# A change to a kernel

A Trainium2 kernel in raw Bass. Each change is traced through the code before it is run; then its result is given, and at the end why.

## The inputs

From the reference program:

~~~python
kernel_name = 'mk_gps_d1_gnn_r8_88e38e'
~~~

The reference program's inputs, by name, type and shape:

~~~text
x: float32 [6250, 256]
src: int32 [200000]
dst: int32 [200000]
L0_gnn_W1: float32 [256, 128]
L0_gnn_b1: float32 [128]
L0_gnn_W2: float32 [128, 1]
L0_gnn_b2: float32 [1]
L0_mix_kln_weight: float32 [8, 1, 32]
L0_mix_kln_bias: float32 [8, 1, 32]
L0_mix_vln_weight: float32 [8, 1, 32]
L0_mix_vln_bias: float32 [8, 1, 32]
L0_ffn_router_w1: float32 [256, 128]
L0_ffn_router_b1: float32 [128]
L0_ffn_router_w2: float32 [128, 6]
L0_ffn_router_b2: float32 [6]
L0_ffn_expert_w1: float32 [6, 256, 256]
L0_ffn_expert_b1: float32 [6, 256]
L0_ffn_expert_w2: float32 [6, 256, 256]
L0_ffn_expert_b2: float32 [6, 256]
L0_ffn_expert_w3: float32 [6, 256, 256]
L0_ffn_expert_b3: float32 [6, 256]
~~~

## The kernel

This version passes the check below. Parts that the changes do not touch are left out, as marked.

~~~python
from contextlib import ExitStack
import numpy as np
import concourse.bass as bass
from concourse import mybir
ALU = mybir.AluOpType
ACT = mybir.ActivationFunctionType
AX = mybir.AxisListType
F32 = mybir.dt.float32
I32 = mybir.dt.int32
U32 = mybir.dt.uint32
P = 128
NODES, DIM = 6250, 256
EDGES = 200000
HID = 128
HEADS = 8
HEAD_DIM = DIM // HEADS
EXPERTS = 6
HALVES = DIM // P
LN_EPS = 1e-5
HEAD_EPS = 1e-5
BLOCKS = -(-NODES // P)
LAST_ROWS = NODES - (BLOCKS - 1) * P
ROW = DIM + 1
LEVELS = 18
# ... lines 25 to 30 stand in the diff
DST_MASK = 2**DST_BITS - 1
BLOCK_SHIFT = DST_BITS + 7
KEY_BASE = 0x38000000
PAD_KEY = float(np.array([KEY_BASE | (BLOCKS * P) << DST_BITS], np.int32).view(np.float32)[0])
CHUNKS = -(-EDGES // P)
GROUP = 11
GROUPS_PER_BLOCK = 3
STEPS_PER_BLOCK = GROUP * GROUPS_PER_BLOCK
STEPS = STEPS_PER_BLOCK * BLOCKS
assert STEPS >= CHUNKS + BLOCKS - 1
# ... lines 41 to 57 left out
    return level not in (TURNED, LEVELS - 1, LEVELS)
# ... lines 59 to 73 left out
def gps_layer(nc, a, out, y_table):
    with ExitStack() as ctx:
        def sb(name, shape, dt=F32):
            return ctx.enter_context(nc.sbuf_tensor(name, shape, dt))
        def sem(name):
            return ctx.enter_context(nc.semaphore(name))
        base = sb("base", [P, BLOCKS, DIM])
# ... lines 81 to 98 left out
        gathered = gath_mem[:, 0:GROUP * ROW].rearrange("p (s n) -> p s n", s=GROUP)
        onehot = sort_mem[:, :].rearrange("p (s n) -> p s n", s=STEPS_PER_BLOCK)
        used = [0]
        def early(n):
            at = used[0]
            used[0] += n
            assert used[0] <= (BLOCKS + 1) * ROW
            return acc_mem[:, at:at + n]
        def slots(t, n=2):
            return t.rearrange("p (s n) -> p s n", s=n)
        xnT = feat_mem[:, :].rearrange("p (h n) -> p h n", h=HALVES)
# ... lines 110 to 121 stand in the diff
        late = [0]
        def after(n):
            at = late[0]
            late[0] += n
            assert late[0] <= HALVES * BLOCKS * P
            return feat_mem[:, at:at + n]
        w1, w2, w3 = (after(EXPERTS * HALVES * DIM).rearrange("p (e h n) -> p e h n", e=EXPERTS, h=HALVES) for _ in range(3))
        x2, xn2, y_acc = after(DIM), after(DIM), after(DIM)
        next_T, this_T = (after(DIM).rearrange("p (h n) -> p h n", h=HALVES) for _ in range(2))
# ... lines 131 to 133 left out
        ident, lane, centre, ones, same_head = (sb(n, [P, P]) for n in ("ident", "lane", "centre", "ones", "same_head"))
        kv = sb("kv", [P, HALVES, P])
        gnn_w1, router_w1 = sb("gnn_w1", [P, HALVES, HID]), sb("router_w1", [P, HALVES, HID])
        gnn_w2, gnn_b1, gnn_b2, router_b1 = (sb(n, [P, 1]) for n in ("gnn_w2", "gnn_b1", "gnn_b2", "router_b1"))
# ... lines 138 to 142 left out
        bound = sb("bound", [P, BLOCKS + 1], I32)
        below = sb("below", [P, 2, BLOCKS + 1])
        cut = acc_mem[:, used[0]:used[0] + (BLOCKS + 1) * (COLS // P)].rearrange("p (b c) -> p b c", b=BLOCKS + 1)
        used[0] += (BLOCKS + 1) * (COLS // P)
        assert used[0] <= (BLOCKS + 1) * ROW
        counts = sb("counts", [BLOCKS, 8])
        chunk_w, neg_block, acc_w = (sb(n, [BLOCKS, P]) for n in ("chunk_w", "neg_block", "acc_w"))
        upto = sb("upto", [BLOCKS, BLOCKS])
        edge_no = sb("edge_no", [P, STEP_TILES])
        last_block, step_limit, late_block = (sb(n, [BLOCKS, 1]) for n in ("last_block", "step_limit", "late_block"))
        late_flag = sb("late_flag", [1, 1], I32)
# ... lines 154 to 160 stand in the diff
        top_f, top_w = sb("top_f", [P, 2]), sb("top_w", [P, 4])
        gate_1, gate_2, gates = (sb(n, [P, EXPERTS]) for n in ("gate_1", "gate_2", "gates"))
        turned = ctx.enter_context(nc.psum_tensor("turned", [P, COLS], F32))
        front = ctx.enter_context(nc.psum_tensor("front", [P, COLS], F32))
        def bank(i):
# ... lines 166 to 176 stand in the diff
        ps_late = turned[0:1, STEPS:STEPS + 1]
        ps_h1, ps_h2 = (bank(n)[:, 0:DIM].rearrange("p (h n) -> p h n", h=HALVES) for n in range(2))
        ps_y = bank(3)[:, 0:DIM]
        ps_x2T = bank(2)[:, 0:DIM].rearrange("p (h n) -> p h n", h=HALVES)
        ps_b3 = bank(2)[:, 0:DIM]
        ps_router = bank(2)[:, DIM:DIM + P]
        ps_l = bank(2)[:, DIM:DIM + EXPERTS]
# ... lines 184 to 192 stand in the diff
            late_ready ffn_step ffn_pass x2_var x2_std x2_norm x2T_ps x2T_ready router_ps router_ready logits_ps logit_max_ready
            exp_ready top_diff_ready top_exp_ready gates_ready gatesT_ps gatesT_ready b3_ps this_ready y_begun
            h1_ps h1_ready h2_ps h2_ready ey_ps ey_added row_stored""".split()
        S = {name: sem(name) for name in names}
# ... lines 197 to 213 stand in the diff
            return t[:, half * HALF:(half + 1) * HALF]
        block = ctx.enter_context(nc.Block())
        @block.sync
        def _(sp):
            sp.dma_start(src_in[0:LOAD_ROWS, :], a["src"].rearrange("(p c) -> p c", p=LOAD_ROWS)).then_inc(S["edges_loaded"], 16)
            sp.dma_start(dst_in[0:LOAD_ROWS, :], a["dst"].rearrange("(p c) -> p c", p=LOAD_ROWS)).then_inc(S["edges_loaded"], 16)
            sp.dma_start(base[:, 0:FULL, :], a["x"][0:FULL * P, :].rearrange("(b p) d -> p b d", p=P)).then_inc(S["x_loaded"], 16)
            sp.wait_ge(S["x_zeroed"], 1)
            sp.dma_start(base[0:LAST_ROWS, FULL, :], a["x"][FULL * P:NODES, :]).then_inc(S["x_loaded"], 16)
            sp.dma_start(gnn_w1[:, :, :], a["L0_gnn_W1"].rearrange("(h p) n -> p h n", p=P)).then_inc(S["small_loaded"], 16)
            sp.dma_start(gnn_b1[:, :], a["L0_gnn_b1"].rearrange("(p o) -> p o", o=1)).then_inc(S["small_loaded"], 16)
# ... lines 225 to 228 left out
            sp.dma_start(router_w2[:, :], a["L0_ffn_router_w2"]).then_inc(S["small_loaded"], 16)
            sp.dma_start(router_b2[:, :], a["L0_ffn_router_b2"].rearrange("(o e) -> o e", o=1)).then_inc(S["small_loaded"], 16)
            sp.dma_start(b3[:, :], a["L0_ffn_expert_b3"]).then_inc(S["small_loaded"], 16)
            with nc.allow_non_contiguous_dma(reason="biases and head weights with the feature on the partition, once"):
                for bias, name in ((b1, "L0_ffn_expert_b1"), (b2, "L0_ffn_expert_b2")):
                    for h in range(HALVES):
                        sp.dma_start(bias[:, :, h], a[name][:, h * P:(h + 1) * P].rearrange("e p -> p e")).then_inc(S["small_loaded"], 16)
                for t, name in ((k_col_w, "kln_weight"), (k_col_b, "kln_bias")):
                    for h in range(HALVES):
                        rows = a["L0_mix_" + name].rearrange("g o c -> (g o c)")[h * P:(h + 1) * P]
                        sp.dma_start(t[:, h:h + 1], rows.rearrange("(p o) -> p o", o=1)).then_inc(S["ln_loaded"], 16)
# ... lines 240 to 252 stand in the diff
            def store_all(first):
                with sp.Fori(0, FULL) as b:
                    sp.wait_ge(S["ey_added"], 1 + EXPERTS * (first + b + 1))
                    sp.dma_start(out[bass.ds(b * P, P), :], y_acc).then_inc(S["row_stored"], 16)
                sp.wait_ge(S["ey_added"], 1 + EXPERTS * (first + BLOCKS))
                sp.dma_start(out[FULL * P:NODES, :], y_acc[0:LAST_ROWS, :]).then_inc(S["row_stored"], 16)
                sp.wait_ge(S["row_stored"], 1 + 16 * (first + BLOCKS))
            store_all(0)
            with sp.If(sp.value_load(late_flag[:, :], min_val=0, max_val=1)):
                store_all(BLOCKS)
        @block.gpsimd
        def _(pool):
# ... lines 265 to 267 left out
            nc.gpsimd.memset(ident[:, :], 0.0).then_inc(S["pool_step"], 1)
# ... lines 269 to 271 left out
            nc.gpsimd.iota(step_limit[:, :], pattern=[[0, 1]], base=STEPS_PER_BLOCK + NORM_AT + 1, channel_multiplier=STEPS_PER_BLOCK,
                           allow_small_or_imprecise_dtypes=True).then_inc(S["pool_step"], 1)
            nc.gpsimd.memset(dst_ahead[:, STEPS:TABLE].bitcast(F32), 0.0).then_inc(S["consts"], 1)
            nc.gpsimd.memset(rel_ahead[:, STEPS:TABLE], 0.0).then_inc(S["consts"], 1)
            nc.gpsimd.memset(ln_eps[:, :], LN_EPS).then_inc(S["consts"], 1)
            nc.gpsimd.memset(ones[:, :], 1.0).then_inc(S["consts"], 1)
            nc.gpsimd.memset(neg_block[:, :], -float(P)).then_inc(S["consts"], 1)
# ... lines 279 to 287 stand in the diff
            nc.gpsimd.iota(edge_no[:, :], pattern=[[P, STEP_TILES]], base=0, channel_multiplier=1,
# ... lines 289 to 295 stand in the diff
                                    pattern=[[1, BLOCKS]], channel_multiplier=-1).then_inc(S["consts"], 1)
            nc.gpsimd.affine_select(out=last_block[:, :], in_=last_block[:, :], compare_op=ALU.not_equal, fill=1.0,
                                    base=-(BLOCKS - 1), pattern=[[0, 1]], channel_multiplier=1).then_inc(S["pool_step"], 1)
# ... lines 299 to 309 stand in the diff
            nc.gpsimd.tensor_tensor(centre[:, :], centre[:, :], ident[:, :], ALU.add).then_inc(S["consts"], 1)
            pool.nop().then_inc(S["zed_ready"], 1)
            pool.wait_ge(S["x_stats_ready"], BLOCKS)
            nc.gpsimd.tensor_scalar(x_bias, x_mean_var[:, :, 1], LN_EPS, None, ALU.add).then_inc(S["pool_step"], 1)
            pool.wait_ge(S["pool_step"], n + 2)
            nc.gpsimd.tensor_tensor(x_rstd, x_bias, minus_half[:, :], ALU.pow).then_inc(S["pool_step"], 1)
            pool.wait_ge(S["pool_step"], n + 3)
            nc.gpsimd.tensor_tensor(x_bias, x_mean_var[:, :, 0], x_rstd, ALU.mult).then_inc(S["pool_step"], 1)
            pool.wait_ge(S["pool_step"], n + 4)
            nc.gpsimd.tensor_scalar(x_bias, x_bias, -1.0, None, ALU.mult).then_inc(S["x_norm"], 1)
# ... lines 320 to 346 stand in the diff
            spread(PAIRS, 1, n)
            n += SPREAD_LINKS * (PAIRS + 1)
            pool.wait_ge(S["gate_ready"], 1)
            nc.gpsimd.tensor_tensor(y_scale, x_rstd, gate, ALU.mult).then_inc(S["y_params"], 1)
            nc.gpsimd.tensor_tensor(y_bias, x_bias, gate, ALU.mult).then_inc(S["y_params"], 1)
            pool.wait_ge(S["ln_loaded"], 16 * N_MIX_LOADS)
            pool.wait_ge(S["z_copied"], 2)
            for h in range(HALVES):
                last = nc.gpsimd.tensor_scalar(diag_sum[:, h, :], ident[:, :], z_sum[:, h:h + 1], None, ALU.mult)
                last.then_inc(S["diag_ready"], 1)
            nc.gpsimd.tensor_tensor(kw_sum, k_col_w, z_sum, ALU.mult).then_inc(S["pool_step"], 1)
            nc.gpsimd.tensor_tensor(kv_a, kv_a, v_row_w, ALU.mult).then_inc(S["pool_step"], 1)
            nc.gpsimd.tensor_scalar(kv_b, v_row_b, float(NODES), None, ALU.mult).then_inc(S["pool_step"], 1)
            pool.wait_ge(S["z_row_ready"], 1)
            nc.gpsimd.tensor_tensor(z_row, z_row, v_row_w, ALU.mult).then_inc(S["pool_step"], 1)
            pool.wait_ge(S["pool_step"], n + 4)
            nc.gpsimd.tensor_tensor(kv_b, kv_b, z_row, ALU.add).then_inc(S["pool_step"], 1)
            pool.wait_ge(S["pool_step"], n + 5)
            for h in range(HALVES):
                nc.gpsimd.tensor_scalar(kv_a[:, h, :], kv_a[:, h, :], k_col_w[:, h:h + 1], None, ALU.mult).then_inc(S["pool_step"], 1)
                nc.gpsimd.tensor_scalar(kv_b[:, h, :], kv_b[:, h, :], k_col_b[:, h:h + 1], None, ALU.mult).then_inc(S["pool_step"], 1)
                nc.gpsimd.tensor_scalar(z_row[:, h, :], v_row_b[:, h, :], kw_sum[:, h:h + 1], None, ALU.mult).then_inc(S["pool_step"], 1)
            pool.wait_ge(S["pool_step"], n + 5 + 3 * HALVES)
            nc.gpsimd.tensor_tensor(kv_a, kv_a, kv_b, ALU.add).then_inc(S["pool_step"], 1)
            pool.wait_ge(S["pool_step"], n + 6 + 3 * HALVES)
            nc.gpsimd.tensor_tensor(kv_a, kv_a, z_row, ALU.add).then_inc(S["pool_step"], 1)
            pool.wait_ge(S["pool_step"], n + 7 + 3 * HALVES)
            nc.gpsimd.tensor_tensor(kv_a, kv_a, same_head[:, :].unsqueeze(1).broadcast_to([P, HALVES, P]),
                                    ALU.mult).then_inc(S["pool_step"], 1)
            pool.wait_ge(S["pool_step"], n + 8 + 3 * HALVES)
            nc.gpsimd.tensor_scalar(kv_a, kv_a, 1.0 / NODES, None, ALU.mult).then_inc(S["pool_step"], 1)
# ... lines 378 to 386 stand in the diff
                for g in range(GROUPS_PER_BLOCK):
                    pool.wait_ge(S["idx_staged"], GROUPS_PER_BLOCK * i + g + 1)
                    for start, end in RUNS:
                        pool.wait_ge(S["sum_ps"], STEPS_PER_BLOCK * i + g * GROUP + end + STEPS_PER_BLOCK - GROUP)
                        pool.nop().then_inc(S["slot_free"], 1)
                        for slot in range(start, end):
                            j = g * GROUP + slot
                            nc.gpsimd.indirect_dma_start(
                                out=gathered[:, slot, :], out_offset=None, in_=y_table,
# ... lines 396 to 403 stand in the diff
            act.wait_ge(S["small_loaded"], 16 * N_SMALL)
            act.wait_ge(S["x_loaded"], 32)
            act.wait_ge(S["x_norm"], 1)
            def norm(u, tiles):
                act.wait_ge(S["xT_ps"], u)
                for s in range(tiles):
                    act.wait_ge(S["x_norm"], 1)
                    nc.scalar.activation(xs[:, s, :], base[:, 2 * u + s, :], ACT.Identity, bias=x_bias[:, bass.ds(2 * u + s, 1)],
                                         scale=x_rstd[:, bass.ds(2 * u + s, 1)]).then_inc(S["xs_ready"], 1)
            def keep_turned(u, tiles):
                act.wait_ge(S["xT_ps"], u + 1)
# ... lines 415 to 466 stand in the diff
                for half in range(2):
                    act.wait_ge(half_turned[half], turns_before(level, bit))
                    if d == HALF:
                        if half == 1:
                            nc.scalar.activation(half_view(into, 1), half_view(turned, 1), ACT.Copy).then_inc(upper_copied[1], 1)
                        else:
                            act.nop().then_inc(upper_copied[0], 1)
# ... lines 474 to 492 stand in the diff
            act.wait_ge(S["steps_ps"], 2)
            act.wait_ge(S["chunk_ready"], 1)
            nc.scalar.activation(step_acc, front[0:1, 0:STEPS], ACT.Copy).then_inc(S["acc_row_ready"], 1)
            act.wait_ge(S["picked_ps"], 1)
            nc.scalar.activation(step_rel, front[:, 0:STEPS], ACT.Copy).then_inc(S["tables_ready"], 1)
            def stage(i, g):
                at = slice(g * GROUP, (g + 1) * GROUP)
                act.wait_ge(S["sum_ps"], STEPS_PER_BLOCK * i + GROUP * (g + 1))
                act.wait_ge(S["tables_ready"], 3)
                nc.scalar.activation(step_idx[:, at], dst_ahead[:, bass.ds(STEPS_PER_BLOCK * i + GROUP * g, GROUP)],
# ... lines 503 to 546 left out
            with nc.scalar.Fori(2, BLOCKS) as i:
# ... lines 548 to 550 left out
            with nc.scalar.If(act.value_load(late_flag[:, :], min_val=0, max_val=1)):
                act_round(None, BLOCKS - 1, False, False, True)
                with nc.scalar.Fori(0, FULL) as b:
                    act_round(None, b + BLOCKS, False, True, True)
# ... lines 555 to 563 stand in the diff
            pe.wait_ge(S["z_zeroed"], 1)
            def turn_rows(u, tiles):
                pe.wait_ge(S["xs_ready"], 2 * u + tiles)
                pe.wait_ge(S["xT_ready"], u)
                for s in range(tiles):
# ... lines 569 to 592 stand in the diff
                    for h in range(HALVES):
                        part = zed[:, s, h * P:(h + 1) * P]
# ... lines 595 to 620 stand in the diff
                    pe.wait_ge(sorted_half[half], instructions_before(level, bit))
# ... lines 622 to 642 stand in the diff
            last.then_inc(S["counts_ps"], 1)
# ... lines 644 to 650 stand in the diff
                    last = nc.tensor.matmul(ps[:, at:to], w[:, :], past_block[:, at:to], start=True, stop=True)
                last.then_inc(S["steps_ps"], 1)
            pe.wait_ge(S["edges_ready"], 2)
# ... lines 654 to 656 left out
            for tile in range(STEP_TILES):
                at, to = tile * P, min(tile * P + P, STEPS)
# ... lines 659 to 678 left out
            def first_layer(n, e):
# ... lines 680 to 683 left out
                for o in range(HALVES):
                    for h in range(HALVES):
                        last = nc.tensor.matmul(ps_h1[:, o, :], w1[:, e, h, o * P:(o + 1) * P], this_T[:, h, :],
                                                start=(h == 0), stop=(h == 1))
                last.then_inc(S["h1_ps"], 1)
            def second_layer(m, e):
                pe.wait_ge(S["h2_ready"], HALVES * m + HALVES)
                pe.wait_ge(S["h1_ready"], HALVES * m + 2 * HALVES)
                for o in range(HALVES):
                    for h in range(HALVES):
                        last = nc.tensor.matmul(ps_h2[:, o, :], w2[:, e, h, o * P:(o + 1) * P], h1_T[:, e % 2, h, :],
                                                start=(h == 0), stop=(h == 1))
                last.then_inc(S["h2_ps"], 1)
            def third_layer(m, e):
                pe.wait_ge(S["ey_added"], m + 1)
                pe.wait_ge(S["h2_ready"], HALVES * m + 2 * HALVES)
                for h in range(HALVES):
                    last = nc.tensor.matmul(ps_y, h2_T[:, e % 2, h, :], w3[:, e, h, :], start=(h == 0), stop=(h == 1))
                last.then_inc(S["ey_ps"], 1)
            def pe_round(i, n, steps, experts, lead):
                for j in range(STEPS_PER_BLOCK):
# ... lines 705 to 718 left out
                    if lead and j == TURN_AT:
                        pe.wait_ge(S["x2_norm"], n + 2)
                        pe.wait_ge(S["y_begun"], n + 1)
                        for h in range(HALVES):
                            last = nc.tensor.transpose(ps_x2T[:, h, :], xn2[:, h * P:(h + 1) * P], ident[:, :])
                        last.then_inc(S["x2T_ps"], 1)
                    if lead and j == ROUTER_AT:
                        pe.wait_ge(S["x2T_ready"], n + 2)
                        for h in range(HALVES):
                            last = nc.tensor.matmul(ps_router, router_w1[:, h, :], next_T[:, h, :], start=(h == 0), stop=(h == 1))
# ... lines 729 to 747 left out
        def _(dve):
# ... lines 749 to 778 left out
            def exchange(level, bit, half):
# ... lines 780 to 804 left out
                for t, op in ((0, ALU.min), (1, ALU.max)):
                    if bit == level - 1:
                        last = nc.vector.scalar_tensor_tensor(o[:, :, t, :], sides[1 - r], -1.0, sides[r], ALU.mult, op)
                    else:
                        last = nc.vector.tensor_tensor(o[:, :, t, :], sides[0], sides[1], op)
# ... lines 810 to 850 left out
            for tile in range(STEP_TILES):
                at, to = tile * P, min(tile * P + P, STEPS)
# ... lines 853 to 870 left out
            def add_sums(i, j):
                at = STEPS_PER_BLOCK * i + j
                place = dve.snap(place_regs[j % GROUP], min_val=0, max_val=BLOCKS * ROW)
                sums = acc_mem[:, bass.ds(place, ROW)]
# ... lines 875 to 877 left out
            def normalise(n, b, steps, piece):
                links = FFN_LINKS * n + piece
# ... lines 880 to 905 left out
            def route(n, j):
                links = FFN_LINKS * n + N_NORM
# ... lines 908 to 984 left out
def kernel(**inputs):
# ... lines 986 to 994 left out
    y_table = nc.dram_tensor("gated_rows", (BLOCKS * P, ROW), F32, kind="Internal").ap()
# ... lines 996 to 998 left out
~~~

## The check

Each version is built for the chip and then run in the instruction-level simulator with its race detector on. The run must end, and the outputs must be finite and agree with the reference within bounds. A version can fail by a data race, a semaphore race, a deadlock, NaN or inf, wrong values, a read of memory that it has not written, or a refusal by the build. The simulator fills memory that was never written with NaN and refuses most reads of bytes that still belong to an earlier tile.

## Change 1, to the kernel above

~~~diff
--- before.py
+++ after.py
@@ -25,6 +25,13 @@
 COLS = 2**LEVELS // P
 HALF = COLS // 2
 TURNED = 7
+FRONT_FIRST = (1, 11)
+FRONT_AT = {8: (11, 14), 9: (14, 17), 10: (17, 20), 11: (20, 22)}
+FRONT_END = 12
+MIX_LEVELS = (15, 16, 17)
+MIX_TILES = 4
+MIX_BATCHES = -(-BLOCKS // MIX_TILES)
+Y_SLOTS = 4
 LOAD_ROWS = 125
 LOAD_COLS = EDGES // LOAD_ROWS
 DST_BITS = 13
@@ -110,12 +117,11 @@
         x_stats = early(6 * BLOCKS).rearrange("p (b n) -> p b n", n=6)
         x_mean_var = early(2 * BLOCKS).rearrange("p (b n) -> p b n", n=2)
         x_rstd, x_bias, gate, y_scale, y_bias = (early(BLOCKS) for _ in range(5))
-        xs, dev, dev2, zed = (slots(early(2 * DIM)) for _ in range(4))
-        xsT = early(2 * DIM).rearrange("p (h n) -> p h n", h=HALVES)
-        mixT = early(DIM).rearrange("p (h n) -> p h n", h=HALVES)
+        xs, dev, zed = (slots(early(2 * DIM)) for _ in range(3))
+        xsT, sqT = (early(2 * DIM).rearrange("p (h n) -> p h n", h=HALVES) for _ in range(2))
         hid = early(2 * P)
-        y_out = slots(early(2 * ROW))
-        dev_sum, dev_r, dev_std = (early(2 * HEADS) for _ in range(3))
+        y_out = slots(early(Y_SLOTS * ROW), Y_SLOTS)
+        std, std_eps, over_std = (early(2 * HEADS) for _ in range(3))
         k_col_w, k_col_b, z_sum, kw_sum = (early(HALVES) for _ in range(4))
         v_row_w, v_row_b, z_row, kv_a, kv_b = (early(DIM).rearrange("p (h n) -> p h n", h=HALVES) for _ in range(5))
         diag_sum = early(DIM).rearrange("p (h n) -> p h n", h=HALVES)
@@ -154,7 +160,8 @@
         ln_eps = sb("ln_eps", [P, 1])
         step_idx = sb("step_idx", [P, STEPS_PER_BLOCK], U32)
         minus_half = sb("minus_half", [P, BLOCKS])
-        half_power, minus_one, over_count, head_eps = (sb(n, [P, 2 * HEADS]) for n in ("half_power", "minus_one", "over_count", "head_eps"))
+        minus_one, head_eps = (sb(n, [P, 2 * HEADS]) for n in ("minus_one", "head_eps"))
+        head_mean = sb("head_mean", [P, P // HEAD_DIM])
         den, stats, mean_var = sb("den", [P, 2]), sb("stats", [P, 6]), sb("mean_var", [P, 2])
         rstd, logit_max, exp_l = sb("rstd", [P, 2]), sb("logit_max", [P, 1]), sb("exp_l", [P, EXPERTS])
         exp_sum, probs, top, top_i = sb("exp_sum", [P, 2]), sb("probs", [P, 8]), sb("top", [P, 8]), sb("top_i", [P, 8], U32)
@@ -166,11 +173,13 @@
             return front[:, i * BANK:(i + 1) * BANK]
         ps_xT = bank(0).rearrange("p (h n) -> p h n", h=HALVES)
         ps_dev = slots(bank(1))
+        ps_devT = bank(1).rearrange("p (h n) -> p h n", h=HALVES)
         ps_hid = bank(2)[:, 0:2 * P]
+        ps_var = bank(2)[:, 2 * P + BLOCKS:2 * P + BLOCKS + 2 * HEADS]
         ps_z = bank(3)[:, 0:HALVES * (P + 1)].rearrange("p (h n) -> p h n", h=HALVES)
         ps_logit = bank(2)[:, 2 * P:2 * P + BLOCKS]
         ps_z_row = bank(0)[:, 0:DIM].rearrange("p (h n) -> p h n", h=HALVES)
-        ps_mix = bank(1)[:, 0:DIM]
+        ps_mix = [front[:, s * MIX_TILES * DIM:(s + 1) * MIX_TILES * DIM].rearrange("p (t n) -> p t n", t=MIX_TILES) for s in range(2)]
         ps_counts = bank(3)[0:BLOCKS, 0:4]
         ps_end = bank(3)[0:BLOCKS, 4:5]
         ps_sum = [turned[:, BANK * i:BANK * i + ROW] for i in range(SUM_BANKS)]
@@ -184,9 +193,9 @@
         ps_gates_T = bank(2)[0:EXPERTS, DIM + P:DIM + 2 * P]
         names = """x_loaded x_zeroed edges_loaded small_loaded ln_loaded consts weights_loaded
             key_step pool_step act_step x_stat x_stats_ready x_norm
-            xs_ready xT_ps xT_ready xT_filed hid_ps hid_ready logit_ps dev_ps dev_ready zed_ready z_summed z_zeroed
-            z_copied diag_ready z_row_ps z_row_ready kv_final gate_ready y_params y_ready
-            mix_staged mix_ps mix_done
+            xs_ready xT_ps xT_ready xT_filed devT_ps square_ready hid_ps hid_ready dev_ps dev_ready var_ps std_ready zed_ready
+            z_summed z_zeroed z_copied diag_ready z_row_ps z_row_ready kv_final gate_ready y_params y_pass y_ready
+            mix_ps mix_done
             fields_ready edges_ready below_ready counts_ps counts_ready ends_ps past_ready steps_ps chunk_ready
             acc_row_ready pick_ready pick_used picked_ps tables_ready acc_zeroed
             idx_staged slot_free onehot_ready sum_ps sum_added
@@ -197,17 +206,14 @@
         sorted_half = [sem("sorted_half0"), sem("sorted_half1")]
         half_turned = [sem("half_turned0"), sem("half_turned1")]
         upper_copied = [sem("upper_copied0"), sem("upper_copied1")]
-        y_stored = [sem("y_stored0"), sem("y_stored1")]
+        y_stored = [sem(f"y_stored{s}") for s in range(Y_SLOTS)]
         rows_in = [sem(f"rows_in{i}") for i in range(GROUP)]
-        N_CONSTS = 20
-        SPREAD_LINKS = 1 + HEAD_DIM.bit_length() - 1 + 4
+        N_CONSTS = 19
+        SPREAD_LINKS = 2
         N_SMALL = 13
         N_MIX_LOADS = 6
         FULL = BLOCKS - 1
         PAIRS = FULL // 2
-        MIX_LEVEL = 11
-        TILES_PER_LEVEL = BLOCKS // (LEVELS - MIX_LEVEL)
-        assert TILES_PER_LEVEL * (LEVELS - MIX_LEVEL) == BLOCKS
         N_NORM, N_ROUTE = 5, 10
         FFN_LINKS = N_NORM + N_ROUTE
         def half_view(t, half):
@@ -240,13 +246,13 @@
             for t, name in ((v_row_w, "vln_weight"), (v_row_b, "vln_bias")):
                 sp.dma_start(t.rearrange("p h n -> p (h n)"),
                              a["L0_mix_" + name].rearrange("g o c -> (g o c)").partition_broadcast(P)).then_inc(S["ln_loaded"], 16)
-            with sp.Fori(0, PAIRS) as i:
-                for s in range(2):
-                    sp.wait_ge(S["y_ready"], 2 * i + s + 1)
-                    sp.dma_start(y_table[bass.ds((2 * i + s) * P, P), :], y_out[:, s, :]).then_inc(y_stored[s], 16)
-            sp.wait_ge(S["y_ready"], BLOCKS)
+            with sp.Fori(0, FULL // Y_SLOTS) as i:
+                for s in range(Y_SLOTS):
+                    sp.wait_ge(S["y_ready"], 2 * (Y_SLOTS * i + s + 1))
+                    sp.dma_start(y_table[bass.ds((Y_SLOTS * i + s) * P, P), :], y_out[:, s, :]).then_inc(y_stored[s], 16)
+            sp.wait_ge(S["y_ready"], 2 * BLOCKS)
             sp.dma_start(y_table[FULL * P:BLOCKS * P, :], y_out[:, 0, :]).then_inc(y_stored[0], 16)
-            sp.wait_ge(S["mix_done"], 1 + BLOCKS)
+            sp.wait_ge(S["mix_done"], MIX_BATCHES)
             for w, name in ((w1, "L0_ffn_expert_w1"), (w2, "L0_ffn_expert_w2"), (w3, "L0_ffn_expert_w3")):
                 for e in range(EXPERTS):
                     sp.dma_start(w[:, e, :, :], a[name][e].rearrange("(h p) n -> p h n", p=P)).then_inc(S["weights_loaded"], 16)
@@ -279,9 +285,8 @@
             nc.gpsimd.memset(acc_w[:, :], float(ROW)).then_inc(S["consts"], 1)
             nc.gpsimd.memset(probs[:, :], -1.0).then_inc(S["consts"], 1)
             nc.gpsimd.memset(minus_half[:, :], -0.5).then_inc(S["consts"], 1)
-            nc.gpsimd.memset(half_power[:, :], 0.5).then_inc(S["consts"], 1)
             nc.gpsimd.memset(minus_one[:, :], -1.0).then_inc(S["consts"], 1)
-            nc.gpsimd.memset(over_count[:, :], 1.0 / (HEAD_DIM - 1)).then_inc(S["consts"], 1)
+            nc.gpsimd.memset(head_mean[:, :], 0.0).then_inc(S["pool_step"], 1)
             nc.gpsimd.memset(head_eps[:, :], HEAD_EPS).then_inc(S["consts"], 1)
             nc.gpsimd.iota(lane[:, :], pattern=[[1, P]], base=0, channel_multiplier=0,
                            allow_small_or_imprecise_dtypes=True).then_inc(S["consts"], 1)
@@ -289,7 +294,7 @@
                            allow_small_or_imprecise_dtypes=True).then_inc(S["consts"], 1)
             nc.gpsimd.iota(step_no, pattern=[[1, STEPS]], base=0, channel_multiplier=0,
                            allow_small_or_imprecise_dtypes=True).then_inc(S["consts"], 1)
-            pool.wait_ge(S["pool_step"], 5)
+            pool.wait_ge(S["pool_step"], 6)
             nc.gpsimd.affine_select(out=ident[:, :], in_=ident[:, :], compare_op=ALU.not_equal, fill=1.0, base=0,
                                     pattern=[[-1, P]], channel_multiplier=1).then_inc(S["consts"], 1)
             nc.gpsimd.affine_select(out=upto[:, :], in_=upto[:, :], compare_op=ALU.is_ge, fill=0.0, base=0,
@@ -299,11 +304,12 @@
             nc.gpsimd.affine_select(out=step_limit[:, :], in_=step_limit[:, :], compare_op=ALU.not_equal, fill=float(2 * STEPS),
                                     base=-(BLOCKS - 1), pattern=[[0, 1]], channel_multiplier=1).then_inc(S["pool_step"], 1)
             pool.wait_ge(S["consts"], N_CONSTS - 1)
-            pool.wait_ge(S["pool_step"], 7)
+            pool.wait_ge(S["pool_step"], 8)
             for h in range(P // HEAD_DIM):
                 part = slice(h * HEAD_DIM, (h + 1) * HEAD_DIM)
                 nc.gpsimd.memset(same_head[part, part], 1.0).then_inc(S["pool_step"], 1)
-            n = 7 + P // HEAD_DIM
+                nc.gpsimd.memset(head_mean[part, h:h + 1], 1.0 / (HEAD_DIM - 1)).then_inc(S["pool_step"], 1)
+            n = 8 + 2 * (P // HEAD_DIM)
             pool.wait_ge(S["pool_step"], n)
             nc.gpsimd.tensor_scalar(centre[:, :], same_head[:, :], -1.0 / HEAD_DIM, None, ALU.mult).then_inc(S["pool_step"], 1)
             pool.wait_ge(S["pool_step"], n + 1)
@@ -320,27 +326,15 @@
             n += 4
             def spread(u, tiles, first):
                 links = first + SPREAD_LINKS * u
-                by_head = [v[:, 0:tiles, :].rearrange("p s (h c) -> p (s h) c", c=HEAD_DIM) for v in (dev, dev2, zed)]
                 heads = tiles * HEADS
-                pool.wait_ge(S["dev_ready"], u + 1)
-                nc.gpsimd.tensor_tensor(by_head[1], by_head[0], by_head[0], ALU.mult).then_inc(S["pool_step"], 1)
-                links += 1
-                pool.wait_ge(S["pool_step"], links)
-                width = HEAD_DIM // 2
-                while width:
-                    pair = (by_head[1][:, :, 0:width], by_head[1][:, :, width:2 * width])
-                    to = pair[0] if width > 1 else dev_sum[:, 0:heads].unsqueeze(2)
-                    nc.gpsimd.tensor_tensor(to, pair[0], pair[1], ALU.add).then_inc(S["pool_step"], 1)
-                    links, width = links + 1, width // 2
-                    pool.wait_ge(S["pool_step"], links)
-                steps = ((dev_r, dev_sum, over_count, ALU.mult), (dev_sum, dev_r, half_power, ALU.pow),
-                         (dev_r, dev_sum, head_eps, ALU.add), (dev_std, dev_r, minus_one, ALU.pow))
-                for to, of, by, op in steps:
-                    nc.gpsimd.tensor_tensor(to[:, 0:heads], of[:, 0:heads], by[:, 0:heads], op).then_inc(S["pool_step"], 1)
-                    links += 1
-                    pool.wait_ge(S["pool_step"], links)
+                by_head = [v[:, 0:tiles, :].rearrange("p s (h c) -> p (s h) c", c=HEAD_DIM) for v in (dev, zed)]
+                pool.wait_ge(S["std_ready"], u + 1)
+                nc.gpsimd.tensor_tensor(std_eps[:, 0:heads], std[:, 0:heads], head_eps[:, 0:heads], ALU.add).then_inc(S["pool_step"], 1)
+                pool.wait_ge(S["pool_step"], links + 1)
+                nc.gpsimd.tensor_tensor(over_std[:, 0:heads], std_eps[:, 0:heads], minus_one[:, 0:heads], ALU.pow).then_inc(S["pool_step"], 1)
+                pool.wait_ge(S["pool_step"], links + 2)
                 pool.wait_ge(S["z_summed"], u + 1)
-                nc.gpsimd.tensor_tensor(by_head[2], by_head[0], dev_std[:, 0:heads].unsqueeze(2).broadcast_to([P, heads, HEAD_DIM]),
+                nc.gpsimd.tensor_tensor(by_head[1], by_head[0], over_std[:, 0:heads].unsqueeze(2).broadcast_to([P, heads, HEAD_DIM]),
                                         ALU.mult).then_inc(S["zed_ready"], 1)
             with nc.gpsimd.Fori(0, PAIRS) as u:
                 spread(u, 2, n)
@@ -378,9 +372,20 @@
             pool.wait_ge(S["pool_step"], n + 9 + 3 * HALVES)
             nc.gpsimd.tensor_tensor(kv[:, :, :], kv_a, ident[:, :].unsqueeze(1).broadcast_to([P, HALVES, P]),
                                     ALU.add).then_inc(S["kv_final"], 1)
-            pool.wait_ge(y_stored[0], 1 + 16 * (PAIRS + 1))
-            pool.wait_ge(y_stored[1], 1 + 16 * PAIRS)
-            pool.wait_ge(S["mix_done"], 1 + BLOCKS)
+            def gated(t, s, rounds):
+                pool.wait_ge(y_stored[s], 1 + 16 * rounds)
+                pool.nop().then_inc(S["y_pass"], 1)
+                nc.gpsimd.tensor_scalar(y_out[:, s, 0:DIM], base[:, t, :], y_scale[:, bass.ds(t, 1)], y_bias[:, bass.ds(t, 1)], ALU.mult,
+                                        ALU.add).then_inc(S["y_ready"], 1)
+                nc.gpsimd.tensor_copy(y_out[:, s, DIM:ROW], gate[:, bass.ds(t, 1)]).then_inc(S["y_ready"], 1)
+            pool.wait_ge(S["y_params"], 2)
+            with nc.gpsimd.Fori(0, FULL // Y_SLOTS) as i:
+                for s in range(Y_SLOTS):
+                    gated(Y_SLOTS * i + s, s, i)
+            gated(FULL, 0, FULL // Y_SLOTS)
+            for s in range(Y_SLOTS):
+                pool.wait_ge(y_stored[s], 1 + 16 * (FULL // Y_SLOTS + (s == 0)))
+            pool.wait_ge(S["mix_done"], MIX_BATCHES)
             pool.wait_ge(S["below_ready"], 4)
             nc.gpsimd.memset(acc_mem[:, :], 0.0).then_inc(S["acc_zeroed"], 1)
             with nc.gpsimd.Fori(0, BLOCKS) as i:
@@ -396,8 +401,7 @@
                                 in_offset=bass.IndirectOffsetOnAxis(ap=step_idx[:, j:j + 1], axis=0)).then_inc(rows_in[slot], 16)
         @block.scalar
         def _(act):
-            act.nop().then_inc(S["mix_done"], 1)
-            for s in range(2):
+            for s in range(Y_SLOTS):
                 act.nop().then_inc(y_stored[s], 1)
             act.nop().then_inc(S["h1_ready"], HALVES)
             act.nop().then_inc(S["h2_ready"], HALVES)
@@ -415,52 +419,50 @@
                 act.wait_ge(S["dev_ps"], u)
                 act.wait_ge(S["xT_filed"], u)
                 nc.scalar.activation(xsT[:, :, 0:tiles * P], ps_xT[:, :, 0:tiles * P], ACT.Copy).then_inc(S["xT_ready"], 1)
-            def hidden(u, tiles):
-                act.wait_ge(S["hid_ps"], u + 1)
-                act.wait_ge(S["logit_ps"], u + 1)
-                nc.scalar.activation(hid[:, 0:tiles * P], ps_hid[:, 0:tiles * P], ACT.Relu, bias=gnn_b1[:, 0:1]).then_inc(S["hid_ready"], 1)
-                act.wait_ge(S["dev_ps"], u + 1)
-                act.wait_ge(S["zed_ready"], u + 1)
-                nc.scalar.activation(dev[:, 0:tiles, :], ps_dev[:, 0:tiles, :], ACT.Copy).then_inc(S["dev_ready"], 1)
             def file_turned(u, tiles):
                 act.wait_ge(S["xT_ready"], u + 1)
                 act.wait_ge(S["x_norm"], 1)
                 nc.scalar.activation(xnT[:, :, bass.ds(2 * P * u, tiles * P)], xsT[:, :, 0:tiles * P], ACT.Copy).then_inc(S["xT_filed"], 1)
+            def front_round(u):
+                tiles, next_tiles, far_tiles = (2 if not isinstance(u, int) or u + k < PAIRS else 1 for k in range(3))
+                act.wait_ge(S["devT_ps"], u + 1)
+                act.wait_ge(S["var_ps"], u)
+                nc.scalar.activation(sqT[:, :, 0:tiles * P], ps_devT[:, :, 0:tiles * P], ACT.Square).then_inc(S["square_ready"], 1)
+                act.wait_ge(S["hid_ps"], u + 1)
+                nc.scalar.activation(hid[:, 0:tiles * P], ps_hid[:, 0:tiles * P], ACT.Relu, bias=gnn_b1[:, 0:1]).then_inc(S["hid_ready"], 1)
+                following = not isinstance(u, int) or u + 1 <= PAIRS
+                if following:
+                    keep_turned(u + 1, next_tiles)
+                act.wait_ge(S["dev_ps"], u + 1)
+                act.wait_ge(S["zed_ready"], u + 1)
+                nc.scalar.activation(dev[:, 0:tiles, :], ps_dev[:, 0:tiles, :], ACT.Copy).then_inc(S["dev_ready"], 1)
+                act.wait_ge(S["var_ps"], u + 1)
+                nc.scalar.activation(std[:, 0:tiles * HEADS], ps_var[:, 0:tiles * HEADS], ACT.Sqrt).then_inc(S["std_ready"], 1)
+                if not isinstance(u, int) or u + 2 <= PAIRS:
+                    norm(u + 2, far_tiles)
+                if following:
+                    file_turned(u + 1, next_tiles)
             norm(0, 2)
             keep_turned(0, 2)
             norm(1, 2)
             file_turned(0, 2)
-            with nc.scalar.Fori(0, PAIRS - 2) as u:
-                hidden(u, 2)
-                keep_turned(u + 1, 2)
-                norm(u + 2, 2)
-                file_turned(u + 1, 2)
-            for u in range(PAIRS - 2, PAIRS):
-                tiles = 2 if u + 1 < PAIRS else 1
-                hidden(u, 2)
-                keep_turned(u + 1, tiles)
-                if u + 2 <= PAIRS:
-                    norm(u + 2, 1)
-                file_turned(u + 1, tiles)
-            hidden(PAIRS, 1)
-            act.wait_ge(S["z_summed"], 1 + PAIRS + 1)
-            nc.scalar.activation(kv_a, ps_z[:, :, 0:P], ACT.Copy).then_inc(S["z_copied"], 1)
-            nc.scalar.activation(z_sum, ps_z[:, :, P], ACT.Copy).then_inc(S["z_copied"], 1)
-            act.wait_ge(S["logit_ps"], 1 + PAIRS + 1)
-            nc.scalar.activation(gate, ps_logit, ACT.Sigmoid, bias=gnn_b2[:, 0:1]).then_inc(S["gate_ready"], 1)
-            act.wait_ge(S["z_row_ps"], HALVES)
-            nc.scalar.activation(z_row, ps_z_row, ACT.Copy).then_inc(S["z_row_ready"], 1)
-            def gated(t, s, pair):
-                act.wait_ge(y_stored[s], 1 + 16 * pair)
-                act.wait_ge(S["y_params"], 2)
-                nc.scalar.activation(y_out[:, s, 0:DIM], base[:, t, :], ACT.Identity, bias=y_bias[:, bass.ds(t, 1)],
-                                     scale=y_scale[:, bass.ds(t, 1)])
-                nc.scalar.activation(y_out[:, s, DIM:ROW], gate[:, bass.ds(t, 1)], ACT.Copy).then_inc(S["y_ready"], 1)
-            act.wait_ge(S["gate_ready"], 1)
-            with nc.scalar.Fori(0, PAIRS) as i:
-                for s in range(2):
-                    gated(2 * i + s, s, i)
-            gated(FULL, 0, PAIRS)
+            front_round(0)
+            with nc.scalar.Fori(*FRONT_FIRST) as u:
+                front_round(u)
+            def finish_front():
+                for u in range(PAIRS - 2, PAIRS + 1):
+                    front_round(u)
+                act.wait_ge(S["z_summed"], 1 + PAIRS + 1)
+                nc.scalar.activation(kv_a, ps_z[:, :, 0:P], ACT.Copy).then_inc(S["z_copied"], 1)
+                nc.scalar.activation(z_sum, ps_z[:, :, P], ACT.Copy).then_inc(S["z_copied"], 1)
+                nc.scalar.activation(gate, ps_logit, ACT.Sigmoid, bias=gnn_b2[:, 0:1]).then_inc(S["gate_ready"], 1)
+                act.wait_ge(S["z_row_ps"], HALVES)
+                nc.scalar.activation(z_row, ps_z_row, ACT.Copy).then_inc(S["z_row_ready"], 1)
+            def keep_mixed(batch):
+                at, to = batch * MIX_TILES, min(batch * MIX_TILES + MIX_TILES, BLOCKS)
+                act.wait_ge(S["mix_ps"], batch + 1)
+                act.wait_ge(S["y_ready"], 2 * to)
+                nc.scalar.activation(base[:, at:to, :], ps_mix[batch % 2][:, 0:to - at, :], ACT.Copy).then_inc(S["mix_done"], 1)
             def copy_upper(level, bit):
                 into = keys[exchanges_before(level, bit) % 2]
                 d = distance(bit)
@@ -474,19 +476,20 @@
                         continue
                     pairs_in, pairs_out = (half_view(t, half).rearrange("p (g t d) -> p g t d", t=2, d=d) for t in (turned, into))
                     nc.scalar.activation(pairs_out[:, :, 1, :], pairs_in[:, :, 1, :], ACT.Copy).then_inc(upper_copied[half], 1)
+            mixed = 0
             for level in range(TURNED + 1, LEVELS + 1):
-                copy_upper(level, level - 1)
-                copy_upper(level, TURNED - 1)
-                first = (level - MIX_LEVEL) * TILES_PER_LEVEL
-                if 0 <= first < BLOCKS:
-                    act.wait_ge(S["kv_final"], 1)
-                    with nc.scalar.Fori(first, first + TILES_PER_LEVEL) as t:
-                        act.wait_ge(S["mix_ps"], t + 1)
-                        act.wait_ge(S["kv_final"], 1)
-                        nc.scalar.activation(mixT, xnT[:, :, bass.ds(t * P, P)], ACT.Copy).then_inc(S["mix_staged"], 1)
-                        act.wait_ge(S["mix_ps"], 1 + t + 1)
-                        act.wait_ge(S["kv_final"], 1)
-                        nc.scalar.activation(base[:, t, :], ps_mix, ACT.Copy).then_inc(S["mix_done"], 1)
+                for bit in (level - 1, TURNED - 1):
+                    copy_upper(level, bit)
+                    if level in MIX_LEVELS:
+                        keep_mixed(mixed)
+                        keep_mixed(mixed + 1)
+                        mixed += 2
+                if level in FRONT_AT:
+                    with nc.scalar.Fori(*FRONT_AT[level]) as u:
+                        front_round(u)
+                if level == FRONT_END:
+                    finish_front()
+            keep_mixed(mixed)
             for n, t in enumerate((dst_of_edge, src_of_edge)):
                 act.wait_ge(S["fields_ready"], n + 1)
                 nc.scalar.activation(t, t.bitcast(I32), ACT.Copy).then_inc(S["edges_ready"], 1)
@@ -555,9 +558,7 @@
                 act_round(None, 2 * BLOCKS - 1, False, True, False)
         @block.tensor
         def _(pe):
-            pe.nop().then_inc(S["logit_ps"], 1)
             pe.nop().then_inc(S["z_summed"], 1)
-            pe.nop().then_inc(S["mix_ps"], 1)
             pe.nop().then_inc(S["sum_ps"], STEPS_PER_BLOCK)
             pe.wait_ge(S["consts"], N_CONSTS)
             pe.wait_ge(S["small_loaded"], 16 * N_SMALL)
@@ -569,24 +570,6 @@
                     for h in range(HALVES):
                         last = nc.tensor.transpose(ps_xT[:, h, s * P:(s + 1) * P], xs[:, s, h * P:(h + 1) * P], ident[:, :])
                 last.then_inc(S["xT_ps"], 1)
-            def hidden(u, tiles):
-                pe.wait_ge(S["xT_ready"], u + 1)
-                pe.wait_ge(S["hid_ready"], u)
-                for h in range(HALVES):
-                    last = nc.tensor.matmul(ps_hid[:, 0:tiles * P], gnn_w1[:, h, :], xsT[:, h, 0:tiles * P], start=(h == 0), stop=(h == 1))
-                last.then_inc(S["hid_ps"], 1)
-                pe.wait_ge(S["dev_ready"], u)
-                for s in range(tiles):
-                    for h in range(HALVES):
-                        last = nc.tensor.matmul(ps_dev[:, s, h * P:(h + 1) * P], xsT[:, h, s * P:(s + 1) * P], centre[:, :],
-                                                start=True, stop=True)
-                last.then_inc(S["dev_ps"], 1)
-            def logit(u, tiles):
-                pe.wait_ge(S["hid_ready"], u + 1)
-                for s in range(tiles):
-                    last = nc.tensor.matmul(ps_logit[:, bass.ds(2 * u + s, 1)], hid[:, s * P:(s + 1) * P], gnn_w2[:, :], start=True,
-                                            stop=True)
-                last.then_inc(S["logit_ps"], 1)
             def sum_z(u, tiles):
                 pe.wait_ge(S["zed_ready"], 1 + u + 1)
                 for s in range(tiles):
@@ -595,26 +578,60 @@
                         nc.tensor.matmul(ps_z[:, h, 0:P], part, part, start=False, stop=False, skip_group_check=True)
                         last = nc.tensor.matmul(ps_z[:, h, P:P + 1], part, ones[:, 0:1], start=False, stop=False, skip_group_check=True)
                 last.then_inc(S["z_summed"], 1)
+            def front_round(u):
+                tiles, next_tiles = (2 if not isinstance(u, int) or u + k < PAIRS else 1 for k in range(2))
+                width = tiles * P
+                if not isinstance(u, int) or u + 1 <= PAIRS:
+                    turn_rows(u + 1, next_tiles)
+                pe.wait_ge(S["xT_ready"], u + 1)
+                pe.wait_ge(S["dev_ready"], u)
+                for h in range(HALVES):
+                    last = nc.tensor.matmul(ps_devT[:, h, 0:width], centre[:, :], xsT[:, h, 0:width], start=True, stop=True)
+                last.then_inc(S["devT_ps"], 1)
+                pe.wait_ge(S["std_ready"], u)
+                for h in range(HALVES):
+                    last = nc.tensor.matmul(ps_hid[:, 0:width], gnn_w1[:, h, :], xsT[:, h, 0:width], start=(h == 0), stop=(h == 1))
+                last.then_inc(S["hid_ps"], 1)
+                pe.wait_ge(S["square_ready"], u + 1)
+                for s in range(tiles):
+                    for h in range(HALVES):
+                        last = nc.tensor.matmul(ps_dev[:, s, h * P:(h + 1) * P], xsT[:, h, s * P:(s + 1) * P], centre[:, :],
+                                                start=True, stop=True)
+                last.then_inc(S["dev_ps"], 1)
+                if not isinstance(u, int) or u:
+                    sum_z(u - 1, 2)
+                pe.wait_ge(S["hid_ready"], u + 1)
+                heads = P // HEAD_DIM
+                for s in range(tiles):
+                    nc.tensor.matmul(ps_logit[:, bass.ds(2 * u + s, 1)], hid[:, s * P:(s + 1) * P], gnn_w2[:, :], start=True, stop=True)
+                    for h in range(HALVES):
+                        at = s * HEADS + h * heads
+                        last = nc.tensor.matmul(ps_var[:, at:at + heads], sqT[:, h, s * P:(s + 1) * P], head_mean[:, :], start=True,
+                                                stop=True)
+                last.then_inc(S["var_ps"], 1)
             turn_rows(0, 2)
-            turn_rows(1, 2)
-            hidden(0, 2)
-            logit(0, 2)
-            with nc.tensor.Fori(1, PAIRS - 1) as u:
-                turn_rows(u + 1, 2)
-                hidden(u, 2)
-                sum_z(u - 1, 2)
-                logit(u, 2)
-            turn_rows(PAIRS, 1)
-            hidden(PAIRS - 1, 2)
-            sum_z(PAIRS - 2, 2)
-            logit(PAIRS - 1, 2)
-            hidden(PAIRS, 1)
-            sum_z(PAIRS - 1, 2)
-            logit(PAIRS, 1)
-            sum_z(PAIRS, 1)
-            pe.wait_ge(S["diag_ready"], HALVES)
-            for h in range(HALVES):
-                nc.tensor.matmul(ps_z_row[:, h, :], ones[:, :], diag_sum[:, h, :], start=True, stop=True).then_inc(S["z_row_ps"], 1)
+            front_round(0)
+            with nc.tensor.Fori(*FRONT_FIRST) as u:
+                front_round(u)
+            def finish_front():
+                for u in range(PAIRS - 2, PAIRS + 1):
+                    front_round(u)
+                sum_z(PAIRS, 1)
+                pe.wait_ge(S["diag_ready"], HALVES)
+                for h in range(HALVES):
+                    nc.tensor.matmul(ps_z_row[:, h, :], ones[:, :], diag_sum[:, h, :], start=True, stop=True).then_inc(S["z_row_ps"], 1)
+            def mix(batch):
+                if batch == 0:
+                    pe.wait_ge(S["kv_final"], 1)
+                if batch >= 2:
+                    pe.wait_ge(S["mix_done"], batch - 1)
+                for t in range(batch * MIX_TILES, min(batch * MIX_TILES + MIX_TILES, BLOCKS)):
+                    sums = ps_mix[batch % 2][:, t % MIX_TILES, :]
+                    nc.tensor.matmul(sums, ident[:, :], base[:, t, :], start=True, stop=False)
+                    for h in range(HALVES):
+                        last = nc.tensor.matmul(sums[:, h * P:(h + 1) * P], xnT[:, h, t * P:(t + 1) * P], kv[:, h, :],
+                                                start=False, stop=(h == 1))
+                last.then_inc(S["mix_ps"], 1)
             def turn(level, bit):
                 held = keys[exchanges_before(level, bit) % 2]
                 for half in range(2):
@@ -622,21 +639,20 @@
                     for at in range(half * HALF, (half + 1) * HALF, P):
                         last = nc.tensor.transpose(turned[:, at:at + P], held[:, at:at + P], ident[:, :])
                     last.then_inc(half_turned[half], 1)
+            mixed = 0
             for level in range(TURNED + 1, LEVELS + 1):
-                turn(level, level - 1)
-                turn(level, TURNED - 1)
-                first = (level - MIX_LEVEL) * TILES_PER_LEVEL
-                if 0 <= first < BLOCKS:
-                    pe.wait_ge(S["kv_final"], 1)
-                    pe.wait_ge(S["dev_ready"], PAIRS + 1)
-                    with nc.tensor.Fori(first, first + TILES_PER_LEVEL) as t:
-                        pe.wait_ge(S["mix_staged"], t + 1)
-                        pe.wait_ge(S["mix_done"], t + 1)
-                        nc.tensor.matmul(ps_mix, ident[:, :], base[:, t, :], start=True, stop=False)
-                        for h in range(HALVES):
-                            last = nc.tensor.matmul(ps_mix[:, h * P:(h + 1) * P], mixT[:, h, :], kv[:, h, :],
-                                                    start=False, stop=(h == 1))
-                        last.then_inc(S["mix_ps"], 1)
+                for bit in (level - 1, TURNED - 1):
+                    turn(level, bit)
+                    if level in MIX_LEVELS:
+                        mix(mixed)
+                        mix(mixed + 1)
+                        mixed += 2
+                if level in FRONT_AT:
+                    with nc.tensor.Fori(*FRONT_AT[level]) as u:
+                        front_round(u)
+                if level == FRONT_END:
+                    finish_front()
+            mix(mixed)
             pe.wait_ge(S["below_ready"], 4)
             for n, (which, at) in enumerate(((0, 0), (0, 1), (1, 1))):
                 last = nc.tensor.matmul(ps_counts[:, n:n + 1], below[:, which, at:at + BLOCKS], ones[:, 0:1], start=True, stop=True)
@@ -644,7 +660,7 @@
             pe.wait_ge(S["counts_ready"], 2)
             nc.tensor.matmul(ps_end, upto[:, :], counts[:, 4:5], start=True, stop=True).then_inc(S["ends_ps"], 1)
             pe.wait_ge(S["past_ready"], 2)
-            pe.wait_ge(S["mix_done"], 1 + BLOCKS)
+            pe.wait_ge(S["mix_done"], MIX_BATCHES)
             for ps, w in ((turned, chunk_w), (front, acc_w)):
                 for at in range(0, STEPS, BANK):
                     to = min(at + BANK, STEPS)
~~~

### Trace

1. The diff in order.
- Constants: `FRONT_FIRST`, `FRONT_AT`, `FRONT_END`, `MIX_LEVELS`, `MIX_TILES`, `Y_SLOTS`.
- `early` buffers: `dev2`, `mixT` and `dev_sum` go; `sqT`, `std`, `std_eps`, `over_std` and a 4-slot `y_out` come.
- SBUF: `half_power` and `over_count` go; `head_mean` comes.
- PSUM: `ps_devT` (bank 1), `ps_var` (bank 2), `ps_mix` as two halves of `front`.
- Semaphores: names change; `y_stored` has four entries; `N_CONSTS` goes 20 to 19; `SPREAD_LINKS` becomes 2.
- SP: store loop over four slots, `mix_done` compared with 13.
- Pool: constants, a short `spread`, and `gated` moved here from ACT.
- ACT and PE: `front_round` woven into levels 8 to 12, mix in 13 batches.

2. Sizes. BLOCKS = 49, FULL = 48, PAIRS = 24. `early` gains 3588 - 3330 = 258 words for the large buffers. The printed regions reach about 6073, and `cut` adds 50*16 = 800, against 12850. `ps_var` is columns 305 to 320 of bank 2, beside `ps_hid` 0 to 255 and `ps_logit` 256 to 304. There is no overlap.

3. Trip counts. Round 0, then 1..10, 11..13, 14..16, 17..19, 20..21, then 22, 23, 24: all 25 rounds. At 22 the far tile count is 1; at 23 the next is 1 and no norm 25 is issued; at 24 tiles is 1. `turn_rows(24, 1)` wants `xs_ready` 49 = 2*24+1, which ACT supplies.

4. Bank 1 holds both `ps_devT` and `ps_dev`. Can PE overwrite what ACT still reads? `ps_devT` of round u follows `pe.wait_ge(S["dev_ready"], u)`, and `ps_dev` follows `pe.wait_ge(S["square_ready"], u + 1)`. Both reads are over.

5. Bank 2: the hid matmul waits `std_ready` u, so ACT's Sqrt of the previous round is over. The logit and var matmuls wait `hid_ready` u+1, so the Relu read is over. The Trainium skill's PSUM page has a start flag clear bits over the whole bank; between the two hid matmuls no other group starts in bank 2, so their sum survives.

6. SBUF reuse. `sqT` and `hid` are rewritten after `act.wait_ge(S["var_ps"], u)`. `xsT` is rewritten after `dev_ps` u+1 and `xT_filed`. `dev` waits `zed_ready` u+1. Pool reads `dev` after only `std_ready`; the dev copy precedes the Sqrt on ACT, whose queue the Trainium skill's PSUM page calls strict FIFO. Issue order alone would not prove completion, but `std_ready` is raised when the Sqrt completes, behind the copy in one ACT stream, and a PE matmul group between them (`var_ps` u+1) separates them too.

7. Cycle between engines in round u? PE's `sum_z(u-1)` wants `zed_ready` u+1, Pool wants `std_ready` u and `z_summed` u, both from round u-1 or earlier. For u = 24: `z_summed` 25 = nop + 24 sums, then `zed_ready` 26, then ACT's wait for `z_summed` 26. This closes.

8. Arithmetic. `centre.T @ xsT` is the transposed deviation because `centre` is symmetric. Its squares against `head_mean` (1/31 in each head's rows) give the variance at column `s*8 + h*4 + head`, matching the `(s h)` order in `spread`. A zero row gives std 0, plus 1e-5, power -1, times 0: finite.

9. Mix. 3 levels * 2 bits * 2 = 12 batches, and the tail `mix(12)` makes 13; it has tile 48 only. Batch 2 waits `mix_done` 1, freeing half 0. `keep_mixed` waits `y_ready` 2*to, so Pool's read of `base` precedes the overwrite. Earlier bank users are finished by `kv_final`, which follows `z_copied`, `gate_ready` and `z_row_ready`.

10. Gated rows. Slot s in trip i waits `y_stored[s]` 1+16i; two Pool increments per tile match SP's 2*(4i+s+1). Tile 48 uses slot 0 after 1+192 and SP waits 98. The final waits are 209 for slot 0 and 193 for the others.

11. `pool_step`. The first wait rises to 6 for the added `head_mean` memset, then 8 with two selects, then n = 8+8 = 16 after the four-trip loop. `spread` uses two links per round. The counts agree.

12. `consts`. Does 19 match? Printed increments before the change: `dst_ahead`, `rel_ahead`, `ln_eps`, `ones`, `neg_block` (5), `acc_w`, `probs`, `minus_half`, `half_power`, `minus_one`, `over_count`, `head_eps` (12), `lane`, `edge_no`, `step_no`, `ident`, `upto` (17), and `centre` last (18). Old Pool waited for 19 before `centre`, so at least two come from left-out lines.

13. Resolving the hidden number. Pool's left-out lines are six: 265 to 267 and 269 to 271. The old wait for `pool_step` 5 has only the `ident` memset and the `step_limit` iota printed, so three of the six supply the rest. Three lines remain, of which at least two increment `consts`. With exactly two the old total is 20, precisely `N_CONSTS`. A third would have left the old constant one below its total. The other engines' left-out lines cannot be ruled out either.

14. After the change both `half_power` and `over_count` memsets are gone, each worth one `consts`. The added `head_mean` memset increments `pool_step`, not `consts`. The total falls by two while `N_CONSTS` falls by one. With the exact old count, 15 + 2 = 17 increments exist when Pool reaches `pool.wait_ge(S["consts"], N_CONSTS - 1)`, which asks for 18. The eighteenth is `centre`, issued by the same queue after that wait. Pool stops for ever, `x_norm` is never raised, and ACT and PE stop behind it. Only a spare increment in the old code would save it.

15. Weighing. Banks, buffers, round counts, mix batches and stores all close. The one open place is the constant count: two increments removed against one subtracted. If the old constant was exact, the hang is certain on every schedule and is met before any data fault. A hidden spare increment would make the version pass, so the forecast is a hang with real doubt.

Verdict before the run: it deadlocks (chance of passing: 42 in 100).

### Result

The version deadlocked.

~~~text
DeadlockException: Deadlock detected!
simulate(): machine quiescent with 5 timeline(s) still parked — deadlock:
  Core 0: PL waits for an instruction of its own.
  The program has branches, so an instruction said to be still to come may never run.
  Core 0: PL is stuck at I-250 (EventSemaphore, just before kernel.py:310): consts (Sem105) is 17 and must be >= 18. PL I-262 (TensorTensor, kernel.py:316) would add 1, but comes 10 instructions after this wait, on the same engine.
  Core 0: DVE is stuck at I-4211 (EventSemaphore, just before kernel.py:815): half_turned0 (Sem189) is 0 and must be >= 1. PE I-1757 (Matmult, kernel.py:640) would add 1, but comes 68 instructions after I-1657, where PE is stuck; 21 more instructions would add to it.
  Core 0: ACT is stuck at I-654 (EventSemaphore, just before kernel.py:415): x_norm (Sem112) is 0 and must be >= 1. PL I-271 (TensorScalarPtr, kernel.py:325) would add 1, but comes 15 instructions after I-250, where PL is stuck.
  Core 0: PE is stuck at I-1657 (EventSemaphore, just before kernel.py:571): consts (Sem105) is 17 and must be >= 19. PL I-262 (TensorTensor, kernel.py:316) would add 1, but comes 10 instructions after I-250, where PL is stuck.
  Core 0: SP is stuck at I-7015 (FusedRegOps, just before kernel.py:252): y_ready (Sem136) is 0 and must be >= 2. PL I-344 (TensorScalarPtr, kernel.py:378) would add 1, but comes 58 instructions after I-250, where PL is stuck; 9 more instructions would add to it.
~~~

## Trying a fix

Step 14 found it. Pool is stuck at I-250 with consts 17 against 18, and the missing increment is its own I-262. PE's 19 is N_CONSTS itself; the true total is 18. SPREAD_LINKS, the pool_step waits and MIX_BATCHES recount correctly, so only N_CONSTS needs mending.

~~~diff
--- before.py
+++ after.py
@@ -209,5 +209,5 @@
         y_stored = [sem(f"y_stored{s}") for s in range(Y_SLOTS)]
         rows_in = [sem(f"rows_in{i}") for i in range(GROUP)]
-        N_CONSTS = 19
+        N_CONSTS = 18
         SPREAD_LINKS = 2
         N_SMALL = 13
~~~

Pool then waits for the 17 increments the message shows, issues centre as the eighteenth, and PE's wait for 18 closes. Both waits still cover every constant. The risk is a second fault that the early hang hid, in the rewoven front rounds, the gated rows on Pool, or left-out waits on mix_done. The printed counts, banks and buffer handovers close, so a pass is likely. Chance of passing: 85 in 100.

The patched version passed the check.

The run confirms that `N_CONSTS = 18` cures the hang, and shows no second fault behind it in the front rounds or the gated rows; the patched version was not run on a chip. It gives up nothing of the change. The forecast's "Both waits still cover every constant" is false: Pool's wait for 17 leaves out the `centre` add, which comes after it. PE's wait for 18 includes it.

## Why change 1 failed

The deciding rule comes from the code and the message: a threshold above all the increments that can come before it is never met. Before the change the memsets of `half_power` and `over_count` let Pool reach its threshold ahead of the `centre` add. A chip would hang too (not run), since the Trainium skill's page on debugging hangs lists unsatisfiable semaphore waits as a cause.

The trace in hindsight. The forecast was right, and steps 12 to 14 decided it.

Step 14 is right that ACT and PE stop behind Pool, but only ACT is parked on `x_norm`; PE is parked on `consts` itself, 17 against 19.

Step 6 is false where it offers as separation "a PE matmul group between them (`var_ps` u+1)". Those matmuls wait for `hid_ready`, raised before the `dev` copy, so they may finish before that copy does. The failing run stopped before this code. The patched version ran it and passed with the race detector on, which does not make the matmul group a separation.

Step 13 rested on left-out lines, and its split of the six was a guess. The reported 17, less the 15 printed increments, bears out two hidden ones and rules out the spare one.

To carry over. When a change removes or adds instructions that raise a counted semaphore, recount every increment by the semaphore it names and compare the change in total with the change in the threshold constant. An added memset may raise a different semaphore from the ones removed.
